# A change to a kernel

A Trainium2 kernel in raw Bass. Each change is traced through the code before it is run; then its result is given, and at the end why.

## The inputs

From the reference program:

~~~python
kernel_name = 'mk_adaln_d1_jaxref_r8_b7d60c'
_drawn_inputs = setup_inputs
def setup_inputs(seed: int=0):
    np.random.seed(seed)
    _w = jnp.asarray
    def _L0_attn_setup():
        import jax, jax.numpy as jnp
        import numpy as np
        B, T, HID = (1, 256, 256)
        H = 16
        D = HID // H
        EPS = 1e-05
        def _layer_norm(x, eps=1e-05):
            mu = jnp.mean(x, axis=-1, keepdims=True)
            var = jnp.mean((x - mu) ** 2, axis=-1, keepdims=True)
            return (x - mu) * jax.lax.rsqrt(var + eps)
        def _feature_map(x, gamma, beta):
            return _layer_norm(x * gamma + beta)
        key = jax.random.key(seed)
        ks = jax.random.split(key, 8)
        s = HID ** (-0.5)
        return {'hidden_states': jax.random.normal(ks[0], (B, T, HID), jnp.float32), 'Wq': jax.random.normal(ks[1], (HID, HID), jnp.float32) * s, 'Wk': jax.random.normal(ks[2], (HID, HID), jnp.float32) * s, 'Wv': jax.random.normal(ks[3], (HID, HID), jnp.float32) * s, 'Wo': jax.random.normal(ks[4], (HID, HID), jnp.float32) * s, 'gamma': 1.0 + 0.1 * jax.random.normal(ks[5], (D,), jnp.float32), 'beta': 0.1 * jax.random.normal(ks[6], (D,), jnp.float32)}
    _L0_attn_in = _L0_attn_setup()
    def _L0_ffn_setup():
        import jax, jax.numpy as jnp
        import numpy as np
        DIM_IN = 256
        DIM_HIDDEN = 1024
        key = jax.random.key(seed)
        k_x, k_g, k_u, k_d = jax.random.split(key, 4)
        s_in = 1.0 / np.sqrt(DIM_IN)
        s_hid = 1.0 / np.sqrt(DIM_HIDDEN)
        x = jax.random.normal(k_x, (4, 256, DIM_IN), dtype=jnp.float32)
        w_gate = jax.random.uniform(k_g, (DIM_HIDDEN, DIM_IN), jnp.float32, -s_in, s_in)
        w_up = jax.random.uniform(k_u, (DIM_HIDDEN, DIM_IN), jnp.float32, -s_in, s_in)
        w_down = jax.random.uniform(k_d, (DIM_IN, DIM_HIDDEN), jnp.float32, -s_hid, s_hid)
        return {'x': x, 'w_gate': w_gate, 'w_up': w_up, 'w_down': w_down}
    _L0_ffn_in = _L0_ffn_setup()
    _L0_c = _w((lambda *s: np.random.randn(*s).astype(np.float32) * 0.05)(4, 256))
    _L0_wmod = _w((lambda *s: np.random.randn(*s).astype(np.float32) * 0.05)(256, 6 * 256) * 256 ** (-0.5))
    _d = {'L0_attn_hidden_states': _L0_attn_in['hidden_states'], 'L0_attn_Wq': _L0_attn_in['Wq'], 'L0_attn_Wk': _L0_attn_in['Wk'], 'L0_attn_Wv': _L0_attn_in['Wv'], 'L0_attn_Wo': _L0_attn_in['Wo'], 'L0_attn_gamma': _L0_attn_in['gamma'], 'L0_attn_beta': _L0_attn_in['beta'], 'L0_ffn_w_gate': _L0_ffn_in['w_gate'], 'L0_ffn_w_up': _L0_ffn_in['w_up'], 'L0_ffn_w_down': _L0_ffn_in['w_down'], 'L0_c': _L0_c, 'L0_wmod': _L0_wmod}
    _x0 = _d['L0_attn_hidden_states']
    _d['L0_attn_hidden_states'] = jax.random.normal(jax.random.fold_in(jax.random.key(seed), 1), (4, 1024, 256), dtype=_x0.dtype)
    del _x0
    return _d
def setup_inputs(seed=0):
    import zlib
    import numpy as np
    out = dict(_drawn_inputs(seed))
    spreads = {}
    factors = {}
    for name, (base, spread) in spreads.items():
        noise = np.random.default_rng([zlib.crc32(name.encode()), seed]).standard_normal(out[name].shape)
        drawn = base * np.exp(spread * noise) if base else spread * noise
        out[name] = jnp.asarray(drawn.astype(out[name].dtype))
    for name, factor in factors.items():
        out[name] = (out[name] * factor).astype(out[name].dtype)
    return out
~~~

## The kernel

This version passes the check below. Parts that the changes do not touch are left out, as marked.

~~~python
import numpy as np
import concourse.bass as bass
from concourse import mybir
from concourse.alu_op_type import AluOpType as ALU
P = 128
BATCH, SEQ, HID = 4, 1024, 256
HEADS, D = 16, 16
FFN = 1024
LN_EPS = 1e-5
ATT_EPS = 1e-5
KT = HID // P
TILES = BATCH * SEQ // P
TPB = SEQ // P
R = D - 1
NF = R * (R + 1) // 2
PARTS = 3
DV = D + 1
PAIRS = HEADS // 2
HALF = HEADS // 2
# ... lines 20 to 22 left out
def shape_constants():
    helmert = np.zeros((D, D))
# ... lines 25 to 43 left out
    uq = np.concatenate([feat, zero, feat, zero] * 2)
    uk = np.zeros((P, 2 * P))
# ... lines 46 to 51 left out
def wait(eng, sem, count):
    if isinstance(count, int) and count <= 0:
        return
    eng.wait_ge(sem, count)
def build(nc, x, w_q, w_k, w_v_t, w_o_t, gamma, beta, w_gate_t, w_up_t, w_down_t, c_t, w_mod, const32, const16, out):
# ... lines 57 to 62 left out
    with ctx:
        def sb(name, shape, dt=F32):
            return ctx.enter_context(nc.sbuf_tensor(name, [P] + shape, dt))
# ... lines 66 to 70 left out
        ident, helmert, mix = c32[:, 0:P], c32[:, P:2 * P], c32[:, 2 * P:3 * P]
        c16 = sb("c16", [4 * P], F16)
        ident16, uq, uk = c16[:, 0:P], c16[:, P:2 * P], c16[:, 2 * P:4 * P]
        xs = sb("xs", [TILES, HID])
# ... lines 75 to 82 stand in the diff
        keep = sb("keep", [TILES])
        bias_p = sb("bias_p", [3, P], BF16)
        bias_r = sb("bias_r", [P])
        bias_rows = sb("bias_rows", [2 * HID], BF16)
        bias_sel = sb("bias_sel", [P], BF16)
        wqk_hi, wqk_lo = sb("wqk_hi", [KT, 2 * HID], F32R), sb("wqk_lo", [KT, 2 * HID], F32R)
        wvo_hi, wvo_lo = sb("wvo_hi", [2, KT, HID], F32R), sb("wvo_lo", [2, KT, HID], F32R)
        wf_hi, wf_lo = sb("wf_hi", [3, 2048], F32R), sb("wf_lo", [3, 2048], F32R)
        tick = sb("tick", [4])
        bn, mean, rstd = sb("bn", [TILES, 6]), sb("mean", [TILES]), sb("rstd", [TILES])
        na, nb, nd = sb("na", [TILES]), sb("nb", [TILES]), sb("nd", [TILES])
        xn = sb("xn", [HID])
        hT = sb("hT", [KT, P])
# ... lines 96 to 111 stand in the diff
        h2_hi1, h2_lo1 = sb("h2_hi1", [KT, ST * P], F32R), sb("h2_lo1", [KT, ST * P], F32R)
        h2_hi = [wvo_hi[:, :, :, :].rearrange("p i k n -> p i (k n)"), h2_hi1[:, :, :]]
# ... lines 114 to 119 stand in the diff
        h2 = at[:, HALF:HEADS, :].rearrange("p (k i) n -> p k (i n)", k=KT)
        sg = fq[:, 0:HALF, :].rearrange("p (k i) n -> p k (i n)", k=2)
        g = fq[:, HALF:HEADS, :].rearrange("p (k i) n -> p k (i n)", k=2)
        yb = fk[:, 0:HALF, :].rearrange("p (i k) n -> p i (k n)", i=ST)
        ob = fk[:, HALF:HEADS, :].rearrange("p (i k) n -> p i (k n)", i=ST)
        big = [ps("big0", [1024]), ps("big1", [1024])]
        acc = ps("acc", [2, 512])
        c0, c1 = ps("c0", [512]), ps("c1", [512])
        c2 = acc[:, 1, :]
        acc_h = acc[:, 0, 0:HEADS * DV].rearrange("p (h d) -> p h d", h=HEADS)
        c2_h = acc[:, 1, 0:HEADS * DV].rearrange("p (h d) -> p h d", h=HEADS)
        ld_small, ld_wmod, ld_win, ld_x, ld_ffn = (sem(n) for n in ("ld_small", "ld_wmod", "ld_win", "ld_x", "ld_ffn"))
        pr = {n: sem("pr_" + n) for n in (
            "gu", "betbc", "siluc", "silucb", "mods", "gates", "wqk", "bias", "modt", "g1", "g2", "gfin", "wqkhi",
            "bp1", "br1", "bp2", "bp3", "rows0", "rows", "sel0", "sel", "vp0", "vp", "wvohi", "wvolo", "wqklo", "keep0", "keep",
            "fkpad", "gabs", "tick", "bn", "root")}
        nr = {n: sem("nr_" + n) for n in ("m", "mean", "d", "d2", "v", "a", "ae", "s", "y", "t", "u", "r")}
        names = ("xn", "xT", "hT", "h_hi", "h_split", "qk", "v", "sq",
# ... lines 138 to 144 stand in the diff
        fb = {n: sem("f_" + n) for n in (
            "wfh", "wfl", "xn2", "hTp", "h2", "h2hi", "h2lo",
# ... lines 147 to 149 left out
        def _(sp):
# ... lines 151 to 153 left out
            sp.dma_start(gam[:, :], gamma).then_inc(ld_small, 16)
            sp.dma_start(bet[:, :], beta).then_inc(ld_small, 16)
            for i, w in enumerate((w_q, w_k, w_v_t, w_o_t)):
                sp.dma_start(w_in[:, i, :, :], w.rearrange("(k p) n -> p k n", p=P)).then_inc(ld_win, 16)
# ... lines 158 to 171 left out
        def split_product(out_ap, a_hi, a_lo, b_hi, b_lo, ktiles, first=True, last=True):
            mm = None
            for k in range(ktiles):
                for i, (a, b) in enumerate(((a_hi, b_hi), (a_lo, b_hi), (a_hi, b_lo))):
                    mm = nc.tensor.matmul(out_ap, a(k), b(k), start=first and k == 0 and i == 0,
                                          stop=last and k == ktiles - 1 and i == 2, skip_group_check=True)
            return mm
        @block.tensor
        def _(pe):
            pe.wait_ge(ld_small, 80)
            pe.wait_ge(ld_win, 64)
            pe.wait_ge(pr["gu"], 1)
            for qk in range(2):
# ... lines 185 to 194 stand in the diff
                for k in range(KT):
                    for i in range(KT):
                        o = (j * KT + k) * BATCH
                        mm = nc.tensor.matmul(big[0][:, o:o + BATCH],
                                              wmod[:, i, param * HID + k * P:param * HID + (k + 1) * P], silu_c[:, i, :],
                                              start=i == 0, stop=i == KT - 1)
            mm.then_inc(pr["mods"], 1)
            pe.wait_ge(pr["silucb"], 1)
            for j, param in enumerate((2, 5)):
                for b in range(BATCH):
                    dst = (big[1][:, b * HID:(b + 1) * HID] if j == 0 else
                           acc[:, b // 2, (b % 2) * HID:(b % 2 + 1) * HID])
                    for i in range(KT):
                        mm = nc.tensor.matmul(dst, silu_cb[:, i, b, :], wmod[:, i, param * HID:(param + 1) * HID],
                                              start=i == 0, stop=i == KT - 1)
            mm.then_inc(pr["gates"], 1)
            for n in ("wqkhi", "wqklo", "modt", "gfin", "br1", "wvohi", "wvolo", "rows", "sel"):
                pe.wait_ge(pr[n], 3 if n == "rows" else 1)
            def x_transpose(n):
                pe.wait_ge(s["xn"], n + 1)
                for k in range(KT):
                    mm = nc.tensor.transpose(c0[:, k * P:(k + 1) * P], xn[:, k * P:(k + 1) * P], ident)
                mm.then_inc(s["xT"], 1)
            def project_qk(n):
                pe.wait_ge(s["h_hi"], n + 1)
                pe.wait_ge(s["h_split"], n + 1)
                nc.tensor.matmul(c0[:, :], bias_sel[:, :], bias_rows[:, :], start=True, stop=False, skip_group_check=True)
# ... lines 222 to 228 stand in the diff
                    mm = nc.tensor.matmul(out_ap, a, parts(p), start=start and i == 0, stop=stop and i == 4,
                                          skip_group_check=True)
                return mm
            def o_transpose(n):
                pe.wait_ge(s["o_n"], n + 1)
                for k in range(KT):
                    mm = nc.tensor.transpose(c1[:, k * P:(k + 1) * P],
                                             o_n[:, :, :].rearrange("p h d -> p (h d)")[:, k * P:(k + 1) * P], ident)
                mm.then_inc(s["oTp"], 1)
            def o_project(n):
                pe.wait_ge(s["oT_hi"], n + 1)
                pe.wait_ge(s["oT_lo"], n + 1)
                split_product(c2[:, 0:HID], lambda k: oT_hi[:, k, :], lambda k: oT_lo[:, k, :],
# ... lines 242 to 278 stand in the diff
                    for j in range(PAIRS):
                        mm = nc.tensor.transpose(c[:, :].bitcast(F16)[:, j * P:(j + 1) * P],
# ... lines 281 to 341 stand in the diff
            wd = [w[:, 2, :].rearrange("p (m n) -> p m n", m=MT) for w in (wf_hi, wf_lo)]
            def h2_transpose(t):
                pe.wait_ge(fb["xn2"], t + 1)
                for k, c in enumerate((c0, c1)):
                    for i in range(ST):
                        mm = nc.tensor.transpose(c[:, i * P:(i + 1) * P], xn2[:, i, k * P:(k + 1) * P], ident)
                mm.then_inc(fb["hTp"], 1)
            def gate_up(t, m, buf):
                b = big[m % 2]
                if isinstance(t, int) and t == 0:
                    wait(pe, fb["g"], m - 1)
# ... lines 353 to 358 left out
            def down(t, m):
# ... lines 360 to 363 left out
                for i in range(ST):
                    tok = slice(i * P, (i + 1) * P)
                    mm = split_product(acc[:, i // 2, (i % 2) * HID:(i % 2 + 1) * HID],
# ... lines 367 to 392 left out
        def _(act):
# ... lines 394 to 401 left out
            nc.scalar.activation(wvo_hi[:, :, :, :], w_in[:, 2:4, :, :], ACT.Copy).then_inc(pr["wvohi"], 1)
            def modulate(n):
                act.wait_ge(s["xT"], n + 1)
                wait(act, s["h_split"], n)
                for k in range(KT):
                    a = nc.scalar.activation(hT[:, k, :], c0[:, k * P:(k + 1) * P], ACT.Identity,
                                             scale=modt[:, 0, k, bass.ds(n, 1)], bias=modt[:, 1, k, bass.ds(n, 1)])
# ... lines 409 to 415 stand in the diff
                wait(act, s["ry0"], n)
                nc.scalar.activation(rs[:, :], ra[:, :], ACT.Sqrt).then_inc(s["rs"], 1)
            def o_hi(n):
                act.wait_ge(s["oTp"], n + 1)
                nc.scalar.activation(oT_hi[:, :, :].rearrange("p k n -> p (k n)"), c1[:, 0:HID],
# ... lines 421 to 464 stand in the diff
                src = big[1][:, :] if j == 0 else acc[:, :, :].rearrange("p a n -> p (a n)")
                a = nc.scalar.activation(gtmp[1][:, j * BATCH * HID:(j + 1) * BATCH * HID], src, ACT.Abs)
            a.then_inc(pr["gabs"], 1)
            act.wait_ge(pr["modt"], 4)
            act.wait_ge(nr["ae"], 1)
            nc.scalar.activation(nb[:, :], na[:, :], ACT.Sqrt).then_inc(nr["s"], 1)
# ... lines 471 to 483 stand in the diff
            act.preload_act_table(ACT.Silu)
            def modulate2(t):
                act.wait_ge(fb["hTp"], t + 1)
                wait(act, fb["h2lo"], t)
                for k, c in enumerate((c0, c1)):
# ... lines 489 to 491 left out
            def super_tile(t, last):
                for m in range(MT):
                    act.wait_ge(fb["gate"], t * MT + m + 1)
                    if isinstance(t, int) and t == 0:
                        wait(act, fb["g"], m - 1)
                    else:
                        act.wait_ge(fb["g"], t * MT + m - 1)
                    nc.scalar.activation(sg[:, m % 2, :], big[m % 2][:, 0:512], ACT.Silu).then_inc(fb["sg"], 1)
# ... lines 500 to 503 left out
            with act.Fori(0, SUPERS // 2 - 1) as u:
                super_tile(u * 2 + 1, False)
                super_tile(u * 2 + 2, False)
            super_tile(SUPERS - 1, True)
# ... lines 508 to 520 stand in the diff
            nc.vector.memset(keep[:, 0:TILES:TPB], 0.0).then_inc(pr["keep"], 1)
# ... lines 522 to 529 stand in the diff
            with dve.Fori(0, TILES) as t:
                nc.vector.bn_stats(bn[:, bass.ds(t, 1), :].rearrange("p a d -> p (a d)"),
                                   xs[:, bass.ds(t, 1), :].rearrange("p a d -> p (a d)")).then_inc(pr["bn"], 1)
            dve.wait_ge(pr["bn"], TILES)
# ... lines 534 to 538 left out
            tt(wvo_lo[:, :, :, :], w_in[:, 2:4, :, :], wvo_hi[:, :, :, :].bitcast(F32), ALU.subtract).then_inc(pr["wvolo"], 1)
            dve.wait_ge(pr["bias"], 1)
            b_full = big[0][:, 512:512 + P]
            cp(bias_p[:, 0, :], b_full).then_inc(pr["bp1"], 1)
            dve.wait_ge(pr["bp1"], 1)
            tt(bias_r[:, :], b_full, bias_p[:, 0, :], ALU.subtract).then_inc(pr["br1"], 1)
            dve.wait_ge(pr["br1"], 1)
            cp(bias_p[:, 1, :], bias_r[:, :]).then_inc(pr["bp2"], 1)
# ... lines 547 to 553 left out
            for j in range(4):
                src = big[0][:, j * KT * BATCH:(j + 1) * KT * BATCH].rearrange("p (k b) -> p k b", k=KT)
# ... lines 556 to 560 left out
            for j in range(2):
                src = big[1][:, :] if j == 0 else acc[:, :, :].rearrange("p a n -> p (a n)")
# ... lines 563 to 599 left out
            def layer_norm(n):
                wait(dve, s["xT"], n)
                ts(xn[:, :], row(n), mean[:, bass.ds(n, 1)], rstd[:, bass.ds(n, 1)],
                   ALU.subtract, ALU.mult).then_inc(s["xn"], 1)
            def split_h(n):
                dve.wait_ge(s["hT"], n + 1)
                wait(dve, s["v"], n)
                cp(h_hi[:, :, :], hT[:, :, :]).then_inc(s["h_hi"], 1)
                dve.wait_ge(s["h_hi"], n + 1)
                tt(h_lo[:, :, :], hT[:, :, :], h_hi[:, :, :].bitcast(F32), ALU.subtract).then_inc(s["h_split"], 1)
            def head_sums(n):
                dve.wait_ge(s["sq"], n + 1)
                nc.vector.tensor_reduce(rt[:, :], sq[:, :, :], axis=AX.X, op=ALU.add).then_inc(s["ss"], 1)
                dve.wait_ge(s["ss"], n + 1)
                ts(ra[:, :], rt[:, :], 1.0 / D, LN_EPS, ALU.mult, ALU.add).then_inc(s["ra"], 1)
            def head_norms(n):
# ... lines 616 to 618 left out
                nc.vector.scalar_tensor_tensor(rt[:, :], ry[:, :], -0.5, ry[:, :], ALU.mult, ALU.mult).then_inc(s["rt0"], 1)
                dve.wait_ge(s["rt0"], n + 1)
                tt(rt[:, :], rt[:, :], ra[:, :], ALU.mult).then_inc(s["rt1"], 1)
# ... lines 622 to 629 stand in the diff
                wait(dve, s["qTp"], n)
# ... lines 631 to 652 stand in the diff
                                               ALU.mult, ALU.subtract).then_inc(s["msr"], 1)
                dve.wait_ge(s["msr"], n + 1)
                cp(part[1], rest).then_inc(s["ms2"], 1)
# ... lines 656 to 662 stand in the diff
                dve.wait_ge(s["rden"], n + 1)
                tt(o_n[:, :, :], acc_h[:, :, 0:D], rden[:, :].unsqueeze(2).broadcast_to([P, HEADS, D]),
                   ALU.mult).then_inc(s["o_n"], 1)
            def o_lo(n):
                dve.wait_ge(s["oT_hi"], n + 1)
                tt(oT_lo[:, :, :].rearrange("p k n -> p (k n)"), c1[:, 0:HID],
                   oT_hi[:, :, :].rearrange("p k n -> p (k n)").bitcast(F32), ALU.subtract).then_inc(s["oT_lo"], 1)
            def gate_y(n):
                dve.wait_ge(s["y"], n + 1)
                tt(yg[:, :], c2[:, 0:HID], gates[:, 0, bass.ds(n // TPB, 1), :].rearrange("p a d -> p (a d)"),
                   ALU.mult).then_inc(s["yg"], 1)
# ... lines 674 to 676 left out
            def low(name, n, i, w=P):
                full, hi, lo = {"fk": (fk, fk_hi, fk_lo), "at": (at, at_hi, at_lo), "fq": (fq, fq_hi, fq_lo)}[name]
# ... lines 679 to 710 stand in the diff
            dve.wait_ge(pr["keep"], 1)
            norms(1)
            layer_norm(0)
# ... lines 714 to 724 stand in the diff
            stats2(TILES - 1)
            dve.wait_ge(s["bn2"], TILES)
            norms(2)
            def layer_norm2(t):
                wait(dve, fb["hTp"], t)
# ... lines 730 to 733 left out
            def split_h2(t, buf):
                dve.wait_ge(fb["h2"], t + 1)
                cp(h2_hi[buf], h2[:, :, :]).then_inc(fb["h2hi"], 1)
                dve.wait_ge(fb["h2hi"], t + 1)
                tt(h2_lo[buf], h2[:, :, :], h2_hi[buf].bitcast(F32), ALU.subtract).then_inc(fb["h2lo"], 1)
# ... lines 739 to 770 left out
        def _(pool):
            nc.gpsimd.memset(tick[:, :], 0.0).then_inc(pr["tick"], 1)
            pool.wait_ge(pr["tick"], 1)
            def low_parts(n):
                pool.wait_ge(s["q_hi"], n + 1)
                nc.gpsimd.tensor_tensor(q16[:, :, 2:4, :], qn[:, 0:HEADS, :].unsqueeze(2).broadcast_to([P, HEADS, 2, D]),
                                        q16[:, :, 0:2, :], ALU.subtract).then_inc(s["q_lo"], 1)
                pool.wait_ge(s["k_hi"], n + 1)
                nc.gpsimd.tensor_tensor(k16[:, :, 1:4:2, :], qn[:, HEADS:, :].unsqueeze(2).broadcast_to([P, HEADS, 2, D]),
                                        k16[:, :, 0:4:2, :], ALU.subtract).then_inc(s["k_lo"], 1)
            def mask(n):
                for i in range(2):
                    a = at[:, i * HALF:(i + 1) * HALF, :]
                    pool.wait_ge(s[f"at{i}"], n + 1)
                    nc.gpsimd.tensor_tensor(tick[:, 2 + i:3 + i], tick[:, 0:1], tick[:, 1:2], ALU.add).then_inc(pr["tick"], 1)
                    nc.gpsimd.affine_select(out=a, in_=a, pattern=[[0, HALF], [1, P]], compare_op=ALU.is_ge, fill=0.0,
                                            base=0, channel_multiplier=-1).then_inc(s[f"am{i}"], 1)
            def residual(n):
# ... lines 789 to 817 stand in the diff
                wait(pool, fb["stored"], t * 16)
                nc.gpsimd.tensor_tensor(ob[:, :, :], xs[:, bass.ds(t * ST, ST), :], yb[:, :, :], ALU.add).then_inc(fb["ob"], 1)
            finish(0)
            with pool.Fori(1, SUPERS) as t:
# ... lines 822 to 851 left out
~~~

## The check

Each version is built for the chip and then run in the instruction-level simulator with its race detector on. The run must end, and the outputs must be finite and agree with the reference within bounds. A version can fail by a data race, a semaphore race, a deadlock, NaN or inf, wrong values, a read of memory that it has not written, or a refusal by the build. The simulator fills memory that was never written with NaN and refuses most reads of bytes that still belong to an earlier tile.

## Change 1, to the kernel above

~~~diff
--- before.py
+++ after.py
@@ -75,8 +75,6 @@
         wmod = sb("wmod", [KT, 6 * HID])
         raw = wmod[:, :, :].rearrange("p k n -> p (k n)")[:, 0:KT * FFN]
         gam, bet = sb("gam", [1]), sb("bet", [1])
-        gu = sb("gu", [P])
-        bet_bc = sb("bet_bc", [P])
         silu_c = sb("silu_c", [KT, BATCH])
         modt = sb("modt", [4, KT, TILES])
         gates = sb("gates", [2, BATCH, HID])
@@ -96,16 +94,16 @@
         h_hi, h_lo = sb("h_hi", [KT, P], F32R), sb("h_lo", [KT, P], F32R)
         sq = sb("sq", [2 * HEADS, D])
         ra, rs, ry, rt = sb("ra", [2 * HEADS]), sb("rs", [2 * HEADS]), sb("ry", [2 * HEADS]), sb("rt", [2 * HEADS])
-        qn = sb("qn", [2 * HEADS, D])
+        qn = sq
         q16, k16 = sb("q16", [HEADS, 4, D], F16), sb("k16", [HEADS, 4, D], F16)
         v_r1 = sb("v_r1", [HEADS, D])
-        vp = sb("vp", [HEADS, PARTS, DV], BF16)
+        vp = sb("vp", [2, HEADS, PARTS, DV], BF16)
         qT, kT = sb("qT", [PAIRS, P], F16), sb("kT", [PAIRS, P], F16)
         fk, fk_hi, fk_lo = sb("fk", [HEADS, P]), sb("fk_hi", [HEADS, P], F16), sb("fk_lo", [HEADS, P], F16)
         at, at_hi, at_lo = sb("at", [HEADS, P]), sb("at_hi", [HEADS, P], F16), sb("at_lo", [HEADS, P], F16)
         fq, fq_hi, fq_lo = sb("fq", [HEADS, P]), sb("fq_hi", [HEADS, P], F16), sb("fq_lo", [HEADS, P], F16)
         state = sb("state", [HEADS, DV])
-        ms_r, ms = sb("ms_r", [HEADS, DV]), sb("ms", [PARTS, HEADS, DV], BF16)
+        ms_r, ms = sb("ms_r", [HEADS, DV]), sb("ms", [2, PARTS, HEADS, DV], BF16)
         den, rden, o_n = sb("den", [HEADS]), sb("rden", [HEADS]), sb("o_n", [HEADS, D])
         oT_hi, oT_lo = sb("oT_hi", [KT, P], F32R), sb("oT_lo", [KT, P], F32R)
         yg = sb("yg", [HID])
@@ -114,6 +112,7 @@
         h2_lo = [wvo_lo[:, :, :, :].rearrange("p i k n -> p i (k n)"), h2_lo1[:, :, :]]
         g_hi, g_lo = wqk_hi, wqk_lo
         w_in = fq[:, :, :].rearrange("p (i k a) n -> p i k (a n)", i=4, k=KT)
+        gu, bet_bc = at[:, 0, :], at[:, 1, :]
         silu_cb = at[:, HALF:HEADS, :].rearrange("p (k b) n -> p k b n", k=KT)
         gtmp = [t[:, :, :].rearrange("p h n -> p (h n)") for t in (at, fk)]
         xn2 = at[:, 0:HALF, :].rearrange("p (i k) n -> p i (k n)", i=ST)
@@ -138,7 +137,7 @@
                  "ss", "ra", "rs", "ry0", "rt0", "rt1", "ry", "qn", "q_hi", "k_hi", "q_lo", "k_lo", "v1", "vr1", "v2", "v3",
                  "qTp", "kTp", "qT", "kT", "fk0p", "fk1p", "fk0", "fk1", "fkh0", "fkh1", "fkl0", "fkl1",
                  "sc0p", "sc1p", "at0", "at1", "am0", "am1", "ath0", "ath1", "atl0", "atl1",
-                 "fq0p", "fq1p", "fq0", "fq1", "fqh0", "fqh1", "fql0", "fql1", "intra", "accp", "sdp", "state",
+                 "fq0p", "fq1p", "fq0", "fq1", "fqh0", "fqh1", "fql0", "fql1", "intra0", "intra1", "accp0", "accp1", "sdp", "state",
                  "msp", "ms1", "msr", "ms2", "ms3",
                  "den", "rden", "o_n", "oTp", "oT_hi", "oT_lo", "y", "yg", "x1", "bn2")
         s = {n: sem("s_" + n) for n in names}
@@ -185,10 +184,10 @@
                 for ko in range(KT):
                     for k, c in enumerate((c0, c1)):
                         mm = nc.tensor.matmul(c[:, qk * HID + ko * P:qk * HID + (ko + 1) * P],
-                                              w_in[:, qk, ko, k * P:(k + 1) * P], gu[:, :], start=True, stop=True)
+                                              w_in[:, qk, ko, k * P:(k + 1) * P], gu, start=True, stop=True)
             mm.then_inc(pr["wqk"], 1)
             pe.wait_ge(pr["betbc"], 1)
-            nc.tensor.matmul(big[0][:, 512:512 + P], bet_bc[:, :], helmert, start=True, stop=True).then_inc(pr["bias"], 1)
+            nc.tensor.matmul(big[0][:, 512:512 + P], bet_bc, helmert, start=True, stop=True).then_inc(pr["bias"], 1)
             pe.wait_ge(pr["siluc"], 1)
             pe.wait_ge(ld_wmod, 16)
             for j, param in enumerate((1, 0, 4, 3)):
@@ -222,7 +221,8 @@
                 split_product(c0[:, :], lambda k: h_hi[:, k, :], lambda k: h_lo[:, k, :],
                               lambda k: wqk_hi[:, k, :], lambda k: wqk_lo[:, k, :], KT, first=False).then_inc(s["qk"], 1)
             def project_v(n):
-                split_product(c1[:, 0:HID], lambda k: h_hi[:, k, :], lambda k: h_lo[:, k, :],
+                wait(pe, s["yg"], n - 1)
+                split_product(c2[:, 0:HID], lambda k: h_hi[:, k, :], lambda k: h_lo[:, k, :],
                               lambda k: wvo_hi[:, 0, k, :], lambda k: wvo_lo[:, 0, k, :], KT).then_inc(s["v"], 1)
             def by_parts(out_ap, hi, lo, parts, start, stop):
                 for i, (a, p) in enumerate(((hi, 0), (hi, 1), (hi, 2), (lo, 0), (lo, 1))):
@@ -242,37 +242,55 @@
                               lambda k: wvo_hi[:, 1, k, :], lambda k: wvo_lo[:, 1, k, :], KT).then_inc(s["y"], 1)
             def slot(h):
                 return (h % 2) * (HALF // 2) + h // 2
-            def inside(n):
+            def inside(n, b, i):
                 pe.wait_ge(s["v3"], n + 1)
-                for i in range(2):
-                    pe.wait_ge(s[f"ath{i}"], n + 1)
-                    pe.wait_ge(s[f"atl{i}"], n + 1)
-                    for h in range(HALF):
-                        a, b = i * HALF + slot(h), i * HALF + h
-                        mm = by_parts(acc_h[:, b, :], at_hi[:, a, :], at_lo[:, a, :], lambda p: vp[:, b, p, :],
-                                      b == 0, False)
-                mm.then_inc(s["intra"], 1)
-            def before(n):
+                pe.wait_ge(s[f"ath{i}"], n + 1)
+                pe.wait_ge(s[f"atl{i}"], n + 1)
+                for h in range(HALF):
+                    a, c = i * HALF + slot(h), i * HALF + h
+                    mm = by_parts(acc_h[:, c, :], at_hi[:, a, :], at_lo[:, a, :], lambda p: vp[:, b, c, p, :],
+                                  c == 0, False)
+                mm.then_inc(s[f"intra{i}"], 1)
+            def before(n, b, i):
                 pe.wait_ge(s["ms3"], n + 1)
-                for i in range(2):
-                    pe.wait_ge(s[f"fqh{i}"], n + 1)
-                    pe.wait_ge(s[f"fql{i}"], n + 1)
-                    for h in range(HALF):
-                        a, b = i * HALF + slot(h), i * HALF + h
-                        mm = by_parts(acc_h[:, b, :], fq_hi[:, a, :], fq_lo[:, a, :], lambda p: ms[:, p, b, :], False, True)
-                mm.then_inc(s["accp"], 1)
-            def state_part(n):
+                pe.wait_ge(s[f"fqh{i}"], n + 1)
+                pe.wait_ge(s[f"fql{i}"], n + 1)
+                for h in range(HALF):
+                    a, c = i * HALF + slot(h), i * HALF + h
+                    mm = by_parts(acc_h[:, c, :], fq_hi[:, a, :], fq_lo[:, a, :], lambda p: ms[:, b, p, c, :], False, True)
+                mm.then_inc(s[f"accp{i}"], 1)
+            def state_part(n, b):
                 pe.wait_ge(s["v3"], n + 1)
+                pe.wait_ge(s["msr"], n + 1)
                 for i in range(2):
                     pe.wait_ge(s[f"fkh{i}"], n + 1)
                     pe.wait_ge(s[f"fkl{i}"], n + 1)
                     for h in range(i * HALF, (i + 1) * HALF):
-                        mm = by_parts(c2_h[:, h, :], fk_hi[:, h, :], fk_lo[:, h, :], lambda p: vp[:, h, p, :], True, True)
+                        mm = by_parts(c2_h[:, h, :], fk_hi[:, h, :], fk_lo[:, h, :], lambda p: vp[:, b, h, p, :], True, True)
                 mm.then_inc(s["sdp"], 1)
-            def step(n, front, back):
+            def key_features(n, i):
+                wait(pe, s[f"fqh{i}"], n)
+                for j in range(PAIRS // 2):
+                    mm = nc.tensor.matmul(big[i][:, j * 2 * P:(j + 1) * 2 * P], kT[:, i * PAIRS // 2 + j, :], uk,
+                                          start=True, stop=True)
+                mm.then_inc(s[f"fk{i}p"], 1)
+            def scores(n, i):
+                pe.wait_ge(s[f"fkh{i}"], n + 1)
+                for h in range(HALF):
+                    j, e = i * PAIRS // 2 + h // 2, 64 * (h % 2)
+                    mm = nc.tensor.matmul(big[i][:, slot(h) * P:(slot(h) + 1) * P], kT[e:e + 64, j, :],
+                                          qT[e:e + 64, j, :], start=True, stop=True)
+                mm.then_inc(s[f"sc{i}p"], 1)
+            def query_features(n, i):
+                pe.wait_ge(s[f"at{i}"], n + 1)
+                for e in range(2):
+                    mm = nc.tensor.matmul(big[i][:, e * 512:(e + 1) * 512], uq[64 * e:64 * e + 64, :],
+                                          qT[64 * e:64 * e + 64, i * PAIRS // 2:(i + 1) * PAIRS // 2, :],
+                                          start=True, stop=True)
+                mm.then_inc(s[f"fq{i}p"], 1)
+            def step(n, b, front, back):
                 pe.wait_ge(s["k_lo"], n + 1)
                 pe.wait_ge(s["q_lo"], n + 1)
-                wait(pe, s["vr1"], n)
                 if back:
                     wait(pe, s["oT_lo"], n - 1)
                 for c, x16, done in ((c0, q16, "qTp"), (c1, k16, "kTp")):
@@ -281,61 +299,55 @@
                                                  x16[:, :, :, :].rearrange("p h r d -> p (h r d)")[:, j * P:(j + 1) * P],
                                                  ident16)
                     mm.then_inc(s[done], 1)
-                if front:
-                    pe.wait_ge(s["qT"], n + 1)
+                project_v(n)
+                pe.wait_ge(s["qT"], n + 1)
+                if front:
                     x_transpose(n + 1)
-                if back:
-                    wait(pe, s["yg"], n - 1)
-                    state_part(n - 1)
                 pe.wait_ge(s["kT"], n + 1)
-                for i in range(2):
-                    wait(pe, s[f"fqh{i}"], n)
-                    for j in range(PAIRS // 2):
-                        mm = nc.tensor.matmul(big[i][:, j * 2 * P:(j + 1) * 2 * P], kT[:, i * PAIRS // 2 + j, :], uk,
-                                              start=True, stop=True)
-                    mm.then_inc(s[f"fk{i}p"], 1)
-                project_v(n)
-                if back:
-                    inside(n - 1)
+                key_features(n, 0)
+                key_features(n, 1)
+                if back:
+                    wait(pe, s["o_n"], n - 1)
+                    inside(n - 1, 1 - b, 0)
                 if front:
                     project_qk(n + 1)
-                pe.wait_ge(s["qT"], n + 1)
-                for i in range(2):
-                    pe.wait_ge(s[f"fkh{i}"], n + 1)
-                    for h in range(HALF):
-                        j, e = i * PAIRS // 2 + h // 2, 64 * (h % 2)
-                        mm = nc.tensor.matmul(big[i][:, slot(h) * P:(slot(h) + 1) * P], kT[e:e + 64, j, :],
-                                              qT[e:e + 64, j, :], start=True, stop=True)
-                    mm.then_inc(s[f"sc{i}p"], 1)
-                if back:
-                    before(n - 1)
+                scores(n, 0)
+                scores(n, 1)
+                if back:
+                    inside(n - 1, 1 - b, 1)
                 pe.wait_ge(s["state"], n + 1)
+                pe.wait_ge(s["vr1"], n + 1)
                 nc.tensor.matmul(c2[:, 0:HEADS * DV], mix, state[:, :, :].rearrange("p h d -> p (h d)"),
                                  start=True, stop=True).then_inc(s["msp"], 1)
-                for i in range(2):
-                    pe.wait_ge(s[f"at{i}"], n + 1)
-                    for e in range(2):
-                        mm = nc.tensor.matmul(big[i][:, e * 512:(e + 1) * 512], uq[64 * e:64 * e + 64, :],
-                                              qT[64 * e:64 * e + 64, i * PAIRS // 2:(i + 1) * PAIRS // 2, :],
-                                              start=True, stop=True)
-                    mm.then_inc(s[f"fq{i}p"], 1)
-                if back:
-                    pe.wait_ge(s["v1"], n + 1)
-                    pe.wait_ge(s["vr1"], n + 1)
+                query_features(n, 0)
+                if back:
+                    before(n - 1, 1 - b, 0)
+                query_features(n, 1)
+                if back:
+                    before(n - 1, 1 - b, 1)
+                if front:
+                    state_part(n, b)
+                if back:
                     o_transpose(n - 1)
                     pe.wait_ge(s["msr"], n + 1)
+                    if front:
+                        pe.wait_ge(s["state"], n + 2)
                     o_project(n - 1)
             x_transpose(0)
             project_qk(0)
-            for n in range(3):
-                step(n, True, n > 0)
-            with pe.Fori(3, TILES - 1) as n:
-                step(n, True, True)
-            step(TILES - 1, False, True)
+            for n in range(4):
+                step(n, n % 2, True, n > 0)
+            with pe.Fori(2, TILES // 2 - 1) as u:
+                step(u * 2, 0, True, True)
+                step(u * 2 + 1, 1, True, True)
+            step(TILES - 2, 0, True, True)
+            step(TILES - 1, 1, False, True)
+            wait(pe, s["o_n"], TILES - 1)
+            for i in range(2):
+                inside(TILES - 1, 1, i)
+                before(TILES - 1, 1, i)
+            o_transpose(TILES - 1)
             pe.wait_ge(s["yg"], TILES - 1)
-            inside(TILES - 1)
-            before(TILES - 1)
-            o_transpose(TILES - 1)
             o_project(TILES - 1)
             wg = [w[:, 0, :].rearrange("p (k n) -> p k n", k=KT) for w in (wf_hi, wf_lo)]
             wu = [w[:, 1, :].rearrange("p (k n) -> p k n", k=KT) for w in (wf_hi, wf_lo)]
@@ -409,7 +421,8 @@
                 a.then_inc(s["hT"], 1)
             def head_squares(n):
                 act.wait_ge(s["qk"], n + 1)
-                wait(act, s["ss"], n)
+                wait(act, s["q_lo"], n)
+                wait(act, s["k_lo"], n)
                 nc.scalar.activation(sq[:, :, :].rearrange("p h d -> p (h d)"), c0[:, :], ACT.Square).then_inc(s["sq"], 1)
             def head_roots(n):
                 act.wait_ge(s["ra"], n + 1)
@@ -421,44 +434,54 @@
                                      ACT.Copy).then_inc(s["oT_hi"], 1)
             def flat(t, i, w=P):
                 return t[:, i * HALF:(i + 1) * HALF, 0:w]
-            def step(n, front, back):
+            def key_features(n, i):
+                src = big[i][:, :].rearrange("p (h n) -> p h n", h=HALF)[:, :, 0:NF]
+                act.wait_ge(s[f"fk{i}p"], n + 1)
+                wait(act, s[f"fkl{i}"], n)
+                nc.scalar.activation(flat(fk, i, NF), src, ACT.Square).then_inc(s[f"fk{i}"], 1)
+                wait(act, s["sdp"], n)
+                nc.scalar.activation(flat(fk_hi, i, NF), src, ACT.Square).then_inc(s[f"fkh{i}"], 1)
+            def query_features(n, i):
+                src = big[i][:, :].rearrange("p (h n) -> p h n", h=HALF)
+                act.wait_ge(s[f"fq{i}p"], n + 1)
+                wait(act, s[f"fql{i}"], n)
+                nc.scalar.activation(flat(fq, i), src, ACT.Square).then_inc(s[f"fq{i}"], 1)
+                wait(act, s[f"accp{i}"], n)
+                nc.scalar.activation(flat(fq_hi, i), src, ACT.Square).then_inc(s[f"fqh{i}"], 1)
+            def weights(n, i):
+                act.wait_ge(s[f"sc{i}p"], n + 1)
+                wait(act, s[f"atl{i}"], n)
+                nc.scalar.activation(flat(at, i), big[i][:, :].rearrange("p (h n) -> p h n", h=HALF),
+                                     ACT.Square).then_inc(s[f"at{i}"], 1)
+            def weights_hi(n, i):
+                act.wait_ge(s[f"am{i}"], n + 1)
+                wait(act, s[f"intra{i}"], n)
+                nc.scalar.activation(flat(at_hi, i), flat(at, i), ACT.Copy).then_inc(s[f"ath{i}"], 1)
+            def step(n, b, front, back):
                 act.wait_ge(s["kTp"], n + 1)
                 nc.scalar.activation(kT[:, :, :].rearrange("p j n -> p (j n)"), c1[:, :].bitcast(F16),
                                      ACT.Copy).then_inc(s["kT"], 1)
-                for i in range(2):
-                    src = big[i][:, :].rearrange("p (h n) -> p h n", h=HALF)[:, :, 0:NF]
-                    act.wait_ge(s[f"fk{i}p"], n + 1)
-                    wait(act, s[f"fkl{i}"], n)
-                    nc.scalar.activation(flat(fk, i, NF), src, ACT.Square).then_inc(s[f"fk{i}"], 1)
-                    wait(act, s["sdp"], n)
-                    nc.scalar.activation(flat(fk_hi, i, NF), src, ACT.Square).then_inc(s[f"fkh{i}"], 1)
+                act.wait_ge(s["v"], n + 1)
+                wait(act, s["intra1"], n - 1)
+                wait(act, s["sdp"], n - 1)
+                nc.scalar.activation(vp[:, b, :, 0, 0:D], c2[:, 0:HID].rearrange("p (h d) -> p h d", d=D),
+                                     ACT.Copy).then_inc(s["v1"], 1)
                 if front:
                     modulate(n + 1)
-                for i in range(2):
-                    act.wait_ge(s[f"sc{i}p"], n + 1)
-                    wait(act, s[f"atl{i}"], n)
-                    nc.scalar.activation(flat(at, i), big[i][:, :].rearrange("p (h n) -> p h n", h=HALF),
-                                         ACT.Square).then_inc(s[f"at{i}"], 1)
+                key_features(n, 0)
+                key_features(n, 1)
                 if front:
                     head_squares(n + 1)
-                act.wait_ge(s["v"], n + 1)
-                wait(act, s["intra"], n)
-                nc.scalar.activation(vp[:, :, 0, 0:D], c1[:, 0:HID].rearrange("p (h d) -> p h d", d=D),
-                                     ACT.Copy).then_inc(s["v1"], 1)
-                for i in range(2):
-                    src = big[i][:, :].rearrange("p (h n) -> p h n", h=HALF)
-                    act.wait_ge(s[f"fq{i}p"], n + 1)
-                    wait(act, s[f"fql{i}"], n)
-                    nc.scalar.activation(flat(fq, i), src, ACT.Square).then_inc(s[f"fq{i}"], 1)
-                    wait(act, s["accp"], n)
-                    nc.scalar.activation(flat(fq_hi, i), src, ACT.Square).then_inc(s[f"fqh{i}"], 1)
-                    if front and i == 0:
-                        head_roots(n + 1)
-                for i in range(2):
-                    act.wait_ge(s[f"am{i}"], n + 1)
-                    nc.scalar.activation(flat(at_hi, i), flat(at, i), ACT.Copy).then_inc(s[f"ath{i}"], 1)
+                weights(n, 0)
+                weights(n, 1)
+                if front:
+                    head_roots(n + 1)
+                query_features(n, 0)
+                query_features(n, 1)
+                weights_hi(n, 0)
                 if back:
                     o_hi(n - 1)
+                weights_hi(n, 1)
             act.wait_ge(pr["gates"], 1)
             act.wait_ge(pr["silucb"], 1)
             for j in range(2):
@@ -471,13 +494,16 @@
             modulate(0)
             head_squares(0)
             head_roots(0)
-            for n in range(3):
-                step(n, True, n > 0)
-                act.wait_ge(ld_ffn, 16 * (n + 1))
-                nc.scalar.activation(wf_hi[:, n, :], raw, ACT.Copy).then_inc(fb["wfh"], 1)
-            with act.Fori(3, TILES - 1) as n:
-                step(n, True, True)
-            step(TILES - 1, False, True)
+            for n in range(4):
+                step(n, n % 2, True, n > 0)
+                if n < 3:
+                    act.wait_ge(ld_ffn, 16 * (n + 1))
+                    nc.scalar.activation(wf_hi[:, n, :], raw, ACT.Copy).then_inc(fb["wfh"], 1)
+            with act.Fori(2, TILES // 2 - 1) as u:
+                step(u * 2, 0, True, True)
+                step(u * 2 + 1, 1, True, True)
+            step(TILES - 2, 0, True, True)
+            step(TILES - 1, 1, False, True)
             o_hi(TILES - 1)
             act.wait_ge(nr["ae"], 2)
             nc.scalar.activation(nb[:, :], na[:, :], ACT.Sqrt).then_inc(nr["s"], 1)
@@ -508,13 +534,13 @@
         @block.vector
         def _(dve):
             tt, ts, cp = nc.vector.tensor_tensor, nc.vector.tensor_scalar, nc.vector.tensor_copy
-            nc.vector.memset(vp[:, :, :, :], 0.0).then_inc(pr["vp0"], 1)
+            nc.vector.memset(vp[:, :, :, :, :], 0.0).then_inc(pr["vp0"], 1)
             nc.vector.memset(bias_rows[:, :], 0.0).then_inc(pr["rows0"], 1)
             nc.vector.memset(bias_sel[:, :], 0.0).then_inc(pr["sel0"], 1)
             nc.vector.memset(keep[:, :], 1.0).then_inc(pr["keep0"], 1)
             nc.vector.memset(state[:, :, :], 0.0).then_inc(s["state"], 1)
             dve.wait_ge(pr["keep0"], 1)
-            nc.vector.memset(vp[:, :, 0, D:DV], 1.0).then_inc(pr["vp"], 1)
+            nc.vector.memset(vp[:, :, :, 0, D:DV], 1.0).then_inc(pr["vp"], 1)
             for r in range(3):
                 a = nc.vector.memset(bias_sel[32 * r:32 * r + 1, :], 1.0)
             a.then_inc(pr["sel"], 1)
@@ -522,8 +548,8 @@
             nc.vector.memset(fk_hi[:, :, NF:P], 0.0)
             nc.vector.memset(fk_lo[:, :, NF:P], 0.0).then_inc(pr["fkpad"], 1)
             dve.wait_ge(ld_small, 80)
-            ts(gu[:, :], helmert, gam[:, 0:1], None, ALU.mult).then_inc(pr["gu"], 1)
-            ts(bet_bc[:, :], ident, 0.0, bet[:, 0:1], ALU.mult, ALU.add).then_inc(pr["betbc"], 1)
+            ts(gu, helmert, gam[:, 0:1], None, ALU.mult).then_inc(pr["gu"], 1)
+            ts(bet_bc, ident, 0.0, bet[:, 0:1], ALU.mult, ALU.add).then_inc(pr["betbc"], 1)
             dve.wait_ge(pr["siluc"], 1)
             cp(silu_cb[:, :, :, :], silu_c[:, :, :].unsqueeze(3).broadcast_to([P, KT, BATCH, P])).then_inc(pr["silucb"], 1)
             dve.wait_ge(ld_x, 16 * BATCH)
@@ -622,8 +648,6 @@
                 dve.wait_ge(s["rt1"], n + 1)
                 nc.vector.scalar_tensor_tensor(rt[:, :], rt[:, :], 1.5, ry[:, :], ALU.add, ALU.mult).then_inc(s["ry"], 1)
                 dve.wait_ge(s["ry"], n + 1)
-                wait(dve, s["q_lo"], n)
-                wait(dve, s["k_lo"], n)
                 tt(qn[:, :, :], c0[:, :].rearrange("p (h d) -> p h d", d=D),
                    rt[:, :].unsqueeze(2).broadcast_to([P, 2 * HEADS, D]), ALU.mult).then_inc(s["qn"], 1)
                 dve.wait_ge(s["qn"], n + 1)
@@ -631,22 +655,23 @@
                 wait(dve, s["kTp"], n)
                 cp(q16[:, :, 0:2, :], qn[:, 0:HEADS, :].unsqueeze(2).broadcast_to([P, HEADS, 2, D])).then_inc(s["q_hi"], 1)
                 cp(k16[:, :, 0:4:2, :], qn[:, HEADS:, :].unsqueeze(2).broadcast_to([P, HEADS, 2, D])).then_inc(s["k_hi"], 1)
-            def split_v(n):
+            def split_v(n, b):
                 dve.wait_ge(s["v1"], n + 1)
                 wait(dve, s["v3"], n)
-                tt(v_r1[:, :, :], c1[:, 0:HID].rearrange("p (h d) -> p h d", d=D), vp[:, :, 0, 0:D],
+                tt(v_r1[:, :, :], c2[:, 0:HID].rearrange("p (h d) -> p h d", d=D), vp[:, b, :, 0, 0:D],
                    ALU.subtract).then_inc(s["vr1"], 1)
                 dve.wait_ge(s["vr1"], n + 1)
-                cp(vp[:, :, 1, 0:D], v_r1[:, :, :]).then_inc(s["v2"], 1)
+                cp(vp[:, b, :, 1, 0:D], v_r1[:, :, :]).then_inc(s["v2"], 1)
             def update_state(n):
                 dve.wait_ge(s["sdp"], n + 1)
                 nc.vector.scalar_tensor_tensor(state[:, :, :].rearrange("p h d -> p (h d)"),
                                                state[:, :, :].rearrange("p h d -> p (h d)"), keep[:, bass.ds(n, 1)],
                                                c2[:, 0:HEADS * DV], ALU.mult, ALU.add).then_inc(s["state"], 1)
-            def split_ms(n):
-                part = [ms[:, i, :, :].rearrange("p h d -> p (h d)") for i in range(PARTS)]
+            def split_ms(n, b):
+                part = [ms[:, b, i, :, :].rearrange("p h d -> p (h d)") for i in range(PARTS)]
                 rest = ms_r[:, :, :].rearrange("p h d -> p (h d)")
                 dve.wait_ge(s["msp"], n + 1)
+                wait(dve, s["accp1"], n - 1)
                 ts(part[0], c2[:, 0:HEADS * DV], keep[:, bass.ds(n, 1)], None, ALU.mult).then_inc(s["ms1"], 1)
                 dve.wait_ge(s["ms1"], n + 1)
                 nc.vector.scalar_tensor_tensor(rest, c2[:, 0:HEADS * DV], keep[:, bass.ds(n, 1)], part[0],
@@ -656,7 +681,7 @@
                 dve.wait_ge(s["ms2"], n + 1)
                 tt(part[2], rest, part[1], ALU.subtract).then_inc(s["ms3"], 1)
             def normalize(n):
-                dve.wait_ge(s["accp"], n + 1)
+                dve.wait_ge(s["accp1"], n + 1)
                 ts(den[:, :], acc_h[:, :, D], D * ATT_EPS, None, ALU.add).then_inc(s["den"], 1)
                 dve.wait_ge(s["den"], n + 1)
                 nc.vector.reciprocal(rden[:, :], den[:, :]).then_inc(s["rden"], 1)
@@ -679,32 +704,33 @@
                 hs = slice(i * HALF, (i + 1) * HALF)
                 dve.wait_ge(s[f"{name}h{i}"], n + 1)
                 tt(lo[:, hs, 0:w], full[:, hs, 0:w], hi[:, hs, 0:w], ALU.subtract).then_inc(s[f"{name}l{i}"], 1)
-            def step(n, front, back):
-                if front:
-                    layer_norm(n + 1)
+            def step(n, b, front, back):
                 dve.wait_ge(s["qTp"], n + 1)
                 cp(qT[:, :, :].rearrange("p j n -> p (j n)"), c0[:, :].bitcast(F16)).then_inc(s["qT"], 1)
-                if back:
-                    update_state(n - 1)
+                split_v(n, b)
+                if front:
+                    split_h(n + 1)
                 low("fk", n, 0, NF)
-                if front:
-                    split_h(n + 1)
                 low("fk", n, 1, NF)
                 if front:
                     head_sums(n + 1)
-                split_ms(n)
+                split_ms(n, b)
                 if front:
                     head_norms(n + 1)
+                low("fq", n, 0)
                 if back:
                     normalize(n - 1)
-                split_v(n)
-                wait(dve, s["intra"], n)
+                if front:
+                    update_state(n)
                 low("at", n, 0)
+                if back:
+                    o_lo(n - 1)
                 low("at", n, 1)
-                low("fq", n, 0)
-                if back:
-                    o_lo(n - 1)
+                if back:
                     gate_y(n - 1)
+                if front and not (isinstance(n, int) and n == TILES - 2):
+                    layer_norm(n + 2)
+                if back:
                     stats2(n - 1)
             dve.wait_ge(pr["vp"], 1)
             dve.wait_ge(pr["fkpad"], 1)
@@ -714,11 +740,14 @@
             split_h(0)
             head_sums(0)
             head_norms(0)
-            for n in range(3):
-                step(n, True, n > 0)
-            with dve.Fori(3, TILES - 1) as n:
-                step(n, True, True)
-            step(TILES - 1, False, True)
+            layer_norm(1)
+            for n in range(4):
+                step(n, n % 2, True, n > 0)
+            with dve.Fori(2, TILES // 2 - 1) as u:
+                step(u * 2, 0, True, True)
+                step(u * 2 + 1, 1, True, True)
+            step(TILES - 2, 0, True, True)
+            step(TILES - 1, 1, False, True)
             normalize(TILES - 1)
             o_lo(TILES - 1)
             gate_y(TILES - 1)
@@ -789,29 +818,33 @@
                 pool.wait_ge(s["yg"], n + 1)
                 x1 = xs[:, bass.ds(n, 1), :].rearrange("p a d -> p (a d)")
                 nc.gpsimd.tensor_tensor(x1, x1, yg[:, :], ALU.add).then_inc(s["x1"], 1)
-            def third_v(n):
+            def third_v(n, b):
                 pool.wait_ge(s["v2"], n + 1)
-                nc.gpsimd.tensor_tensor(vp[:, :, 2, 0:D], v_r1[:, :, :], vp[:, :, 1, 0:D], ALU.subtract).then_inc(s["v3"], 1)
+                nc.gpsimd.tensor_tensor(vp[:, b, :, 2, 0:D], v_r1[:, :, :], vp[:, b, :, 1, 0:D], ALU.subtract).then_inc(s["v3"], 1)
             def low_fq1(n):
                 pool.wait_ge(s["fqh1"], n + 1)
                 hs = slice(HALF, HEADS)
                 nc.gpsimd.tensor_tensor(fq_lo[:, hs, :], fq[:, hs, :], fq_hi[:, hs, :], ALU.subtract).then_inc(s["fql1"], 1)
-            def step(n, front, back):
+            def step(n, b, front, back):
+                third_v(n, b)
                 mask(n)
                 if front:
                     low_parts(n + 1)
-                third_v(n)
                 low_fq1(n)
                 if back:
                     residual(n - 1)
             low_parts(0)
-            for n in range(3):
-                step(n, True, n > 0)
-                pool.wait_ge(fb["wfh"], n + 1)
-                nc.gpsimd.tensor_tensor(wf_lo[:, n, :], raw, wf_hi[:, n, :].bitcast(F32), ALU.subtract).then_inc(fb["wfl"], 1)
-            with pool.Fori(3, TILES - 1) as n:
-                step(n, True, True)
-            step(TILES - 1, False, True)
+            for n in range(4):
+                step(n, n % 2, True, n > 0)
+                if n < 3:
+                    pool.wait_ge(fb["wfh"], n + 1)
+                    nc.gpsimd.tensor_tensor(wf_lo[:, n, :], raw, wf_hi[:, n, :].bitcast(F32),
+                                            ALU.subtract).then_inc(fb["wfl"], 1)
+            with pool.Fori(2, TILES // 2 - 1) as u:
+                step(u * 2, 0, True, True)
+                step(u * 2 + 1, 1, True, True)
+            step(TILES - 2, 0, True, True)
+            step(TILES - 1, 1, False, True)
             residual(TILES - 1)
             def finish(t):
                 pool.wait_ge(fb["yb"], t + 1)
~~~

### Trace

1. Hunks in order.
- `gu`, `bet_bc` lose their own SBUF and become `at[:, 0, :]` and `at[:, 1, :]`; `qn = sq`.
- `vp` and `ms` get a leading dimension of 2; `intra`/`accp` become `intra0/1`, `accp0/1`.
- PE: `project_v` moves from `c1` to `c2` (the second `acc` bank) with a `yg` wait. `inside`, `before`, `state_part` take a buffer index, and `state_part(n)` now runs in step n instead of n+1. The step is reordered, four steps are peeled, and the loop is unrolled by two.
- ACT: `head_squares` waits on `q_lo`/`k_lo`; `v1` reads `c2`; the stages are split into helpers.
- DVE: memsets of the wider `vp`; `split_v` on `c2`; `update_state(n)` in step n; `layer_norm(n + 2)` at the end of the step.
- Pool: `third_v` goes first, with b.

2. Space and shape. Removed: 512 + 512 + 2048 = 3072 bytes per partition. Added: 2 × 16·3·17·2 = 3264. Net growth is 192 bytes. The `vp` memset has four free dimensions, and the 4-D tensor layout in the Trainium skill's SBUF page carries those.

3. Do the `at` aliases collide? `gu` and `bet_bc` fill rows 0 and 1 and `silu_cb` fills rows 8 to 15, so they are disjoint. `gtmp[0]` covers all of `at`; its writer is in left-out lines. The printed DVE code waits on `pr["bias"]` before the gates loop, and that increment follows both the `gu` and `bet_bc` reads on PE, whose matmuls complete in program order. Nothing printed fails.

4. `qn = sq`. `tensor_reduce` reads `sq` and increments `ss`, and DVE waits on it before `ra`. `tt(qn...)` therefore follows the reduction. Pool's `low_parts(n)` reads `qn` after `q_hi` and `k_hi`, which cover the DVE readers. ACT's next `head_squares(n+1)` waits `q_lo >= n+1` and `k_lo >= n+1`, so `low_parts(n)` is done. Closed by those two waits.

5. Loops. TILES = 32. The peeled steps are 0 to 3; `Fori(2, 15)` gives n = 4 to 29; then 30 and 31. Parity matches b everywhere. `layer_norm(n + 2)` runs for n = 0 to 29, making tiles 2 to 31; tiles 0 and 1 are made before. n = 30 is excluded as an int. `update_state` runs for n = 0 to 30, so `state` goes from 1 (memset) to 32, and step 31 waits for 32.

6. Bank `c0`. The q transposes wait `q_lo >= n+1`, hence after `qn(n)` has read `c0`. `x_transpose(n+1)` follows `qT`. `project_qk(n+1)` follows `h_hi`, which follows `hT`. Closed. Bank `c1`: the k transposes wait `oT_lo >= n-1`, and `o_transpose(n-1)` follows `kT`. The final `o_transpose(31)` needs `o_n >= 32`, which DVE issues after `o_lo(30)`. Closed.

7. Double buffers. ACT's write of `vp[b]` at n waits `intra1 >= n-1` and `sdp >= n-1`, so tile n-2's readers of the same slot are done. `ms[b]` waits `accp1 >= n-1`, so `before(n-2)` is done. `at_hi` waits `intra{i} >= n`, and `at_lo` follows through `ath{i}`. `acc_h` is reopened after `o_n >= n-1`. Closed.

8. Can step 0 hang? PE: transposes, `project_v(0)`, `qT`, `x_transpose(1)` (xn = 2 from the preamble), key features, `project_qk(1)`. DVE's `split_v(0)` needs `v1`, which ACT gives before `modulate(1)`; `split_h(1)` then follows. Scores need `fkh`; `msp` needs state 1 and `vr1` 1, both available. `state_part(0)` needs `msr` 1 from `split_ms(0)`, `v3` from Pool's first item, and the low parts. `update_state(0)` needs `sdp` 1. No cycle.

9. Bank `c2` in a middle step, n = 10. `project_v(10)` waits `yg >= 9`, so `gate_y(8)`, the last reader, is done. `msp` waits `vr1 >= 11`, after ACT's `v1` read and DVE's `vr1` read. `state_part(10)` waits `msr >= 11`. `o_project(9)` then waits `pe.wait_ge(s["state"], n + 2)`, i.e. 12, so `update_state(10)` has read `c2`. `gate_y(9)` reads it, and `project_v(11)` waits `yg >= 10`. The chain holds, but the `state` wait for the update's read stands inside `if back:`.

10. What protects that read in step 0, where back is `0 > 0`, False? `front` is True, so `state_part(0)` runs and ends with `mm.then_inc(s["sdp"], 1)`. The `back` block that holds the `state` wait is skipped, and PE enters step 1.
- Step 1 waits `k_lo >= 2` and `q_lo >= 2`. Does either imply `update_state(0)`? Pool's `low_parts(1)` waits `q_hi`/`k_hi` 2, incremented in DVE's `head_norms(1)`. In DVE step 0 that comes before `low("fq", 0, 0)` and `update_state(0)`. `mask(0)` in front of it needs only `at0` and `at1` from ACT. So no.
- `wait(pe, s["oT_lo"], n - 1)` has count 0, and the helper returns for `count <= 0`.
- The transposes write `c0` and `c1` and wait for nothing more.
- `project_v(1)`: `wait(pe, s["yg"], n - 1)` again has count 0 and vanishes. Its matmuls write `c2[:, 0:256]`.

11. The other party is DVE's `update_state(0)`, which waits `sdp >= 1` and then reads `c2[:, 0:HEADS * DV]`, 272 columns. It becomes ready at the increment after which PE goes on to `project_v(1)`. Does an earlier PE wait cover it? `h_hi`/`h_split` 2 come from `split_h(1)`, earlier in DVE step 0; `state` 2 is first awaited at step 1's `msp`, after `project_v(1)`; `qT` 2 is also after it. No path orders the DVE read before the PE write. They share bank, partitions and columns. The Trainium skill's PSUM page says TensorE and VectorE on one bank × quadrant must be kept apart by a semaphore and that the hardware does not arbitrate.

12. Other ends. Step 30 has front and back, so it waits `state >= 32` before `o_project(29)`. Step 31 skips `state_part`; `o_project(30)` waits `msr` 32. The last `o_project(31)` waits `yg >= 31`. These close, so the hole is only between steps 0 and 1.

13. Ranking: the unordered pair `update_state(0)` read against `project_v(1)` write of `c2` exists on every schedule, since no semaphore path joins them. Numbers might also come out wrong if PE got ahead, but a race detector meets the missing order first. No deadlock, space or unwritten-read fault was found. Forecast: a data race on the PSUM bank of `c2` at the start of step 1.

Verdict before the run: it fails with a data race (chance of passing: 5 in 100).

### Result

The version failed with a data race.

~~~text
PsumBankConflict: PSUM bank conflict (core 0): PE WRITE(acc) and the earlier DVE READ(acc) both use PSUM bank 5, partitions 0-31, and nothing orders them: the earlier instruction is DVE instruction #115 and engine PE is only synchronized with DVE instructions through #113.
Prior Instruction I-4700 : DVE TensorScalarPtr wait:S[s_sdp]>=1 out=[dt.float32@state_set:[[272, 128], [1, 272]]] in=[dt.float32@state_set:[[272, 128], [1, 272]], dt.float32@keep_set:[[32, 128], [1, 1]], dt.float32@acc_set+512:[[1024, 128], [1, 272]]] op0=AluOpType.mult reverse0=False op1=AluOpType.add reverse1=False apply_transpose=False is_tensor_scalar_addr=False is_scalar_tensor_tensor=True is_tensor_tensor_scan=False negate_second_output=False  update:S[s_state]++1
Current Instruction I-341 :  PE Matmult out=[dt.float32@acc_set+512:[[1024, 128], [1, 256]]] in=[dt.float32r@wvo_hi_set:[[1024, 128], [1, 256]], dt.float32r@h_hi_set:[[256, 128], [1, 128]]] start_tensor_calc=True stop_tensor_calc=False tile_size=(128, 128) tile_position=(0, 0) 
~~~

## Trying a fix

Steps 10 and 11 found it: the DVE TensorScalarPtr waiting on s_sdp>=1 is `update_state(0)`, instruction #115, reading 272 columns of `c2`. The PE Matmult is `project_v(1)`, synchronized only through #113. The `state` wait must follow `front`, not `back`, so that step 0 takes it too.

~~~diff
--- before.py
+++ after.py
@@ -331,6 +331,7 @@
                     o_transpose(n - 1)
                     pe.wait_ge(s["msr"], n + 1)
-                    if front:
-                        pe.wait_ge(s["state"], n + 2)
+                if front:
+                    pe.wait_ge(s["state"], n + 2)
+                if back:
                     o_project(n - 1)
             x_transpose(0)
~~~

In step 0 PE now waits for `state` 2, so `update_state(0)` has read `c2` before `project_v(1)` writes it. Later steps keep their order. The wait cannot close a cycle: ahead of that update DVE needs only `sdp`, the query features and tile 1's norms, whose PE work is already issued. Space and counts stay the same. The remaining risk is a fault in later steps that this early stop hid, perhaps through left-out lines. Chance of passing: 85 in 100.

The patched version passed the check.

The pass confirms the missing `state` wait and shows no second fault in the simulator; the patched version was not run on a chip. The patch cures the fault and keeps the change. The wait also holds step 1's transposes, which do not touch `c2`, behind `update_state(0)`; a wait just before `project_v(1)` would spare them. The forecast's "needs only `sdp`, the query features and tile 1's norms" is false: `split_v` also waits for `v1` and `split_ms` for `msp`. The PE work behind those two is also issued before the new wait, so still no cycle closes.

## Why change 1 failed

Before the change `project_v` wrote `c1`, and the `msp` matmul waited for `state` `n + 1` before it overwrote `c2`. That wait also ran in a step without `back`.

The rule comes from the message and from the Trainium skill's PSUM page: TensorE and VectorE on one bank and quadrant need a semaphore. On a chip an overlap raises `PSUM_COLLISION`, and a late read takes wrong sums into `state`; not run.

The trace in hindsight. The forecast was right. Steps 10 and 11 decided it, and both hold. Recounted: growth 3264 − 3072 = 192 bytes; `Fori(2, 15)` covers n = 4 to 29; `state` ends at 32. Step 3 rested partly on left-out lines, as it said. The patched version's pass shows that no further fault of the change stops this check; that covers the `at` aliases, which step 3 could not close, for the simulator only.

To carry over. When a change moves a PSUM writer to another bank and peels the first steps, list for step 0 and step 1 which waits remain after skipped `back` blocks and zero counts, and check that before each write of that bank a remaining wait, direct or through other waits, covers the other engine's last read of it.
